# A change to a kernel

A Trainium2 kernel in Tile. Each change is traced through the code before it is run; then its result is given, and at the end why.

## The inputs

The reference program's inputs, by name, type and shape:

~~~text
x: float32 [8, 112, 512]
ctx_2048: float32 [8, 375, 512]
L0_attn_W_Q: float32 [16, 128, 512]
L0_attn_W_K: float32 [16, 128, 512]
L0_attn_W_V: float32 [16, 128, 512]
L0_attn_W_O: float32 [16, 512, 128]
L0_xattn_Wq: float32 [512, 512]
L0_xattn_Wg: float32 [512, 512]
L0_xattn_bg: float32 [512]
L0_xattn_Wkv: float32 [1024, 512]
L0_xattn_Wo: float32 [512, 512]
L0_ffn_router_weight: float32 [8, 512]
L0_ffn_router_bias: float32 [8]
L0_ffn_gate_up_proj: float32 [8, 512, 1024]
L0_ffn_gate_up_proj_bias: float32 [8, 1024]
L0_ffn_down_proj: float32 [8, 512, 512]
L0_ffn_down_proj_bias: float32 [8, 512]
~~~

## The kernel

This version passes the check below. Parts that the changes do not touch are left out, as marked.

~~~python
import itertools
import math
from contextlib import ExitStack
import concourse.bass as bass
import concourse.tile as tile
from concourse import mybir
from concourse._compat import with_exitstack
from concourse.masks import make_block_diagonal, make_identity
F32 = mybir.dt.float32
AF = mybir.ActivationFunctionType
I32 = mybir.dt.int32
U32 = mybir.dt.uint32
ALU = mybir.AluOpType
AX = mybir.AxisListType
ET = mybir.EngineType
ORDERED = {ET.PE, ET.DVE, ET.Activation, ET.SP}
P = 128
B, S, D = 8, 112, 512
T = B * S
NT = T // P
HALF = T // 2
C = D // P
NH, DH = 16, 128
G = 4
SC, NSC = 125, 3
XH = 32
E, I = 8, 512
W = 516
XF, XD, XS, XK = 512, 513, 514, 515
NB = T // P
NQ = 4
HB = P // 2
LISTS = (
    (4, slice(0, 1)),
    (5, slice(1, 3)),
    (6, slice(3, 5)),
    (NT, slice(5, 10)),
    (NT, slice(10, 18)),
)
EARLY, PAIRED, STEPS = 5, 13, 18
LISTED = [*range(EARLY), *range(10, 18), *range(EARLY, 10)]
SPREAD = 2
LATE = 5
LANES = [(s % NQ,) for s in range(EARLY)]
LANES += [((1, 2), (3, 0))[s % 2] for s in range(PAIRED - EARLY)]
LANES += [(1,), (2,), (3,), (0,), (1,)]
LN_EPS = 1e-5
X_EPS = 1e-6
ALPHA, LIMIT = 1.702, 7.0
@with_exitstack
def decoder_layer(ctx: ExitStack, tc: tile.TileContext, t_in: dict, out: bass.AP):
    nc = tc.nc
    const = ctx.enter_context(tc.tile_pool(name="const", bufs=1))
    keep = ctx.enter_context(tc.tile_pool(name="keep", bufs=1))
    wts = ctx.enter_context(tc.tile_pool(name="wts", bufs=1))
    small = ctx.enter_context(tc.tile_pool(name="small", bufs=4))
    dram = ctx.enter_context(
        tc.tile_pool(name="dram", bufs=1, space=bass.MemoryType.DRAM)
    )
    psum = ctx.enter_context(
        tc.tile_pool(name="psum", bufs=4, space=bass.MemoryType.PSUM)
    )
    def bank(name: str, tag: str = "mm"):
        return psum.tile([P, 512], F32, tag=tag, name=name)
    slab = [wts.tile([P, C, 512], F32, name=f"slab{i}") for i in range(9)]
    def weights(which: str, i: int, at: int):
        w = slab[at]
        nc.sync.dma_start(out=w.rearrange("p c n -> p (c n)"), in_=t_in[which][i])
        return w
    xe = keep.tile([P, NT, W], F32, tag="xn", name="xn")
    xn = xe[:, :, :D]
    wv1, wv2 = slab[0], slab[1]
    tiles = (0, 1, 3, 4, 5, 2, 6)
    def load_tile(t: int, engine=nc.sync):
        engine.dma_start(out=xn[:, t, :], in_=t_in["x"][t * P : (t + 1) * P, :])
    def load_half(w, i: int, half: int):
        at = slice(half * (C // 2), (half + 1) * (C // 2))
        nc.sync.dma_start(
            out=w[:, at, :].rearrange("p c n -> p (c n)"),
            in_=t_in["wv"][i][:, at.start * 512 : at.stop * 512],
        )
    load_tile(0, nc.scalar)
    for half in range(2):
        load_half(wv1, 0, half)
    for t in tiles[1:3]:
        load_tile(t)
    for half in range(2):
        load_half(wv2, 1, half)
    for t in tiles[3:]:
        load_tile(t)
    ident = const.tile([P, P], F32, name="ident")
    make_identity(nc, ident)
    bdmask = const.tile([P, P], F32, name="bdmask")
    make_block_diagonal(nc, bdmask, XH)
    eps = const.tile([P, 1], F32, name="eps")
    nc.vector.memset(eps, LN_EPS)
    def counting(name: str, shape, pattern):
        c = const.tile(shape, F32, name=name)
        nc.gpsimd.iota(
            c,
            pattern=pattern,
            base=0,
            channel_multiplier=0,
            allow_small_or_imprecise_dtypes=True,
        )
        return c
    before = const.tile([P, P], F32, name="before")
    nc.gpsimd.memset(before, 1.0)
    nc.gpsimd.affine_select(
        out=before,
        in_=before,
# ... lines 112 to 117 left out
    allones = const.tile([P, P], F32, name="allones")
# ... lines 119 to 125 left out
    pairs_ = const.tile([P, (PAIRED - EARLY) // 2, 2, E], F32, name="place_paired")
    for half in range(2):
        nc.gpsimd.iota(
            pairs_[half * HB : (half + 1) * HB],
            pattern=[[1, (PAIRED - EARLY) // 2], [PAIRED - EARLY, 2], [0, E]],
            base=half * (PAIRED - EARLY) // 2,
            channel_multiplier=0,
            allow_small_or_imprecise_dtypes=True,
        )
    place.append(pairs_.rearrange("p i q e -> p (i q) e"))
    upto = counting("upto", [P, NT + 1, E], [[0, NT + 1], [T, E]])
    store = dram.tile([(E * NB + 1) * P, W], F32, name="store")
    parts = dram.tile([2 * T + P, D], F32, name="parts")
    blank = slab[8].rearrange("p c n -> p (c n)")[:, :W]
    nc.vector.memset(blank, 0.0)
    nc.gpsimd.iota(
        blank[:, XK : XK + 1],
        pattern=[[0, 1]],
# ... lines 144 to 151 left out
    gubs = dram.tile([E, 2 * I], F32, name="gubs")
    def turn_biases():
        ps = bank("gubps", "aux")
        nc.tensor.transpose(ps[: 16 * C, :P], gub, ident)
        nc.scalar.copy(gubT, ps[: 16 * C, :P])
        nc.scalar.dma_start(
            out=gubs.rearrange("e (r p) -> (e r) p", p=P), in_=gubT
        )
    def clear(n: int):
        if n < E:
            part = store[n * T : (n + 1) * T, :].rearrange("(b p) w -> p b w", p=P)
            nc.sync.dma_start(
                out=part, in_=blank.unsqueeze(1).broadcast_to([P, NB, W])
            )
        else:
            nc.sync.dma_start(out=store[E * T :, :], in_=blank)
            nc.sync.dma_start(
                out=parts.rearrange("(n p) d -> p n d", p=P),
                in_=blank[:, :D].unsqueeze(1).broadcast_to([P, 2 * NT + 1, D]),
            )
    def transposing(xT, name: str, tiles=range(NT)):
        for t in tiles:
            ps = bank(f"{name}_ps{t}")
            for c in range(C):
# ... lines 176 to 178 left out
            src = ps.rearrange("p (c n) -> p c n", c=C)
            if t % 2 or t and tiles != range(NT):
                nc.scalar.copy(xT[:, :, t * P : (t + 1) * P], src)
            else:
                nc.vector.tensor_copy(xT[:, :, t * P : (t + 1) * P], src)
            yield t
    closing = const.tile([P, 4, NT + LATE], F32, name="closing")
    def closing_stats(i: int, x):
        st = small.tile([P, 6], F32, tag="st", name=f"st_close_{i}")
        nc.vector.bn_stats(st, x)
        nc.vector.bn_aggr(closing[:, 0:2, i], st)
    def closing_roots(a: int, b: int):
        rstd = closing[:, 2, a:b]
        nc.scalar.activation(rstd, closing[:, 1, a:b], AF.Sqrt, bias=eps)
        yield
        nc.vector.reciprocal(rstd, rstd)
        nc.vector.scalar_tensor_tensor(
            closing[:, 3, a:b], closing[:, 0, a:b], -1.0, rstd, ALU.mult, ALU.mult
        )
    def closing_scale(i: int, x, by_act: bool):
        off, rstd = closing[:, 3, i : i + 1], closing[:, 2, i : i + 1]
        if by_act:
            nc.scalar.activation(x, x, AF.Identity, scale=rstd, bias=off)
        else:
            nc.vector.tensor_scalar(x, x, rstd, off, ALU.mult, ALU.add)
    def layernorm(t: int, name: str):
        st = small.tile([P, 6], F32, tag="st", name=f"st_{name}_{t}")
        nc.vector.bn_stats(st, xn[:, t, :])
        mv = small.tile([P, 2], F32, tag="mv", name=f"mv_{name}_{t}")
        nc.vector.bn_aggr(mv, st)
        sd = small.tile([P, 1], F32, tag="sd", name=f"sd_{name}_{t}")
        nc.scalar.activation(sd, mv[:, 1:2], AF.Sqrt, bias=eps)
        rstd = small.tile([P, 1], F32, tag="rstd", name=f"rstd_{name}_{t}")
        nc.vector.reciprocal(rstd, sd)
        nc.vector.tensor_scalar(
            xn[:, t, :], xn[:, t, :], mv[:, 0:1], rstd, ALU.subtract, ALU.mult
        )
    def feature_map(dst, ps, tmp):
        nc.vector.tensor_scalar_min(tmp, ps, 0.0)
        nc.scalar.activation(tmp, tmp, AF.Exp)
        nc.vector.scalar_tensor_tensor(dst, ps, 0.0, tmp, ALU.max, ALU.add)
    def project_and_add(aT, w, tag: str, tiles=range(NT), of="mm"):
        for t in tiles:
            ps = bank(f"{tag}_{t}", of)
            for c in range(C):
                nc.tensor.matmul(
                    ps,
                    aT[:, c, t * P : (t + 1) * P],
                    w[:, c, :],
                    start=(c == 0),
                    stop=(c == C - 1),
                )
            if of != "mm":
                yield
            nc.vector.tensor_add(xn[:, t, :], xn[:, t, :], ps)
            yield t
    xT = keep.tile([P, C, T], F32, tag="xT", name="x0T")
    turned = transposing(xT, "x0T", tiles)
    with tc.tile_pool(name="att", bufs=2) as att:
        low, high = slice(0, C // 2), slice(C // 2, C)
        xs = keep.tile([P, 4, C // 2, HALF], F32, tag="big", name="xs", bufs=2)
        zT = keep.tile([P, G, T], F32, tag="big", name="zT", bufs=2)
# ... lines 241 to 243 left out
        v_buf = [att.tile([S, B, 512], F32, name=f"v{i}", bufs=1) for i in range(2)]
        def combine_tokens(a: int, b: int, xs=xs):
            b11, b12 = xT[:, low, a:b], xT[:, low, HALF + a : HALF + b]
            b21, b22 = xT[:, high, a:b], xT[:, high, HALF + a : HALF + b]
            s1, s2, s3, s4 = (xs[:, i, :, a:b] for i in range(4))
            nc.vector.tensor_sub(s1, b12, b11)
            nc.vector.tensor_sub(s2, b22, s1)
            nc.vector.tensor_sub(s3, b22, b12)
            nc.vector.tensor_sub(s4, b21, s2)
        def combine_weights(out, w1, w2):
            nc.gpsimd.tensor_add(out[:, 0], w2[:, low], w2[:, high])
            nc.gpsimd.tensor_sub(out[:, 1], out[:, 0], w1[:, low])
            nc.gpsimd.tensor_sub(out[:, 2], w1[:, low], w2[:, low])
            nc.gpsimd.tensor_sub(out[:, 3], w1[:, high], out[:, 1])
        def seven(
            name: str, tag: str, w1, w2, ws, cols, turned_: bool, c11, c12, c21, c22, xs=xs, ends=ends
        ):
            x = [xs[:, i, :, cols] for i in range(4)]
            b11, b21, b22 = xT[:, low, cols], xT[:, high, cols], xT[:, high, HALF:]
            b22 = b22[:, :, cols]
            rows, n = (S, 512) if turned_ else (P, HALF)
            def product(ps, a, b_, start: bool):
                for c in range(C // 2):
                    l, r = (b_, a) if turned_ else (a, b_)
                    nc.tensor.matmul(
                        ps[:rows, :n],
                        l[:, c, :],
                        r[:, c, :],
                        start=start and c == 0,
                        stop=c == C // 2 - 1,
                        skip_group_check=not start,
                    )
            e1, e2 = ends[:rows, 0, :n], ends[:rows, 1, :n]
            pa, pb, pc = (bank(f"{name}{i}", tag) for i in "abc")
            u, r, q = (ps[:rows, :n] for ps in (pa, pb, pc))
            product(pa, w1[:, low], b11, True)
            nc.scalar.copy(e1, u)
            product(pb, w1[:, high], b21, True)
            nc.vector.tensor_add(c11, e1, r)
            if turned_:
                yield
            product(pa, ws[1], x[1], False)
            nc.scalar.copy(e2, u)
# ... lines 287 to 289 left out
            nc.vector.tensor_add(c22, e1, q)
            yield
            product(pa, w2[:, high], x[3], False)
            nc.scalar.copy(c21, u)
            yield
            product(pc, ws[3], b22, False)
            nc.vector.tensor_add(c12, e2, q)
# ... lines 297 to 314 left out
        def project_qk(h: int, wq, wk, qk):
            hl = slice(h % G * DH, (h % G + 1) * DH)
            ws = att.tile([P, 4, C // 2, DH], F32, tag="ws", name=f"ws_{h}")
            combine_weights(ws, wq[:, :, hl], wk[:, :, hl])
            q, k = (att.tile([P, T], F32, tag=n, name=f"{n}_{h}") for n in "qk")
            qk.update(q=q, k=k)
            yield from seven(
                f"qk_{h}",
                "mm",
# ... lines 324 to 333 left out
        def patterns(h: int, qk):
            pats = []
            for half in range(2):
                ps = bank(f"sps_{h}_{half}", "aux")
                for i in range(4):
                    rows = slice((half * 4 + i) * S, (half * 4 + i + 1) * S)
                    nc.tensor.matmul(
                        ps[:S, i * S : (i + 1) * S],
                        qk["q"][:, rows],
                        qk["k"][:, rows],
                        start=True,
                        stop=True,
                    )
                p = att.tile([S, 4, S], F32, tag="p", name=f"p_{h}_{half}", bufs=4)
# ... lines 348 to 352 left out
                )
                nc.gpsimd.affine_select(
                    out=p,
                    in_=p,
# ... lines 357 to 362 left out
                nm = small.tile([S, 4], F32, tag="nm", name=f"nm_{h}_{half}")
# ... lines 364 to 366 left out
                rs = small.tile([S, 4], F32, tag="rs", name=f"rs_{h}_{half}")
# ... lines 368 to 372 left out
        def mix(h: int, pats):
            hl, v = h % G, v_buf[h // G % 2]
            for half, p in enumerate(pats):
# ... lines 376 to 380 left out
                pT = att.tile([S, HALF], F32, tag="pT", name=f"pT_{h}_{half}")
                nc.scalar.copy(pT, pps[:S, :HALF])
                yield
                zps = bank(f"zps_{h}_{half}", "aux")
                for i in range(4):
# ... lines 386 to 394 left out
                )
                yield
        def combine_values(w1, w2, at, engine=nc.vector):
            ws = [slab[i].rearrange("p (a c) n -> p a c n", a=2)[:, a] for i in at for a in (0, 1)]
            nc.vector.tensor_add(ws[0], w2[:, low], w2[:, high])
            nc.vector.tensor_sub(ws[1], ws[0], w1[:, low])
            engine.tensor_sub(ws[2], w1[:, low], w2[:, low])
            yield ws
            nc.vector.tensor_sub(ws[3], w1[:, high], ws[1])
        with tc.manual_schedule(engines=ORDERED):
# ... lines 405 to 412 left out
            turn(2)
            rest = combine_values(wv1, wv2, (2, 3), nc.gpsimd)
            next(rest)
            next(first_values[1])
# ... lines 417 to 430 left out
        for h in range(NH + 1):
# ... lines 432 to 454 left out
            if h < NH:
                pats = patterns(h, qk)
            if h % G == 0 and h:
                if h == 2 * G:
                    (ws,) = combine_values(wv1, wv2, (0, 3))
# ... lines 460 to 465 left out
    rw = const.tile([P, C, E], F32, name="rw")
    nc.scalar.dma_start(out=rw.rearrange("p c e -> p (c e)"), in_=t_in["rw"])
    rb = const.tile([P, E], F32, name="rb")
    nc.scalar.dma_start(out=rb, in_=t_in["rb"].partition_broadcast(P))
    rows = const.tile([P, NT, 2], I32, name="rows")
    nc.gpsimd.iota(
        xe[:, :, XK],
        pattern=[[P, NT]],
        base=0,
        channel_multiplier=1,
        allow_small_or_imprecise_dtypes=True,
    )
    def route(t: int):
        x2T = tokens[:, NQ * W + 2 * D :].rearrange("p (c n) -> p c n", c=C)
        ps = bank(f"x2T_ps{t}", "aux")
        for c in range(C):
            nc.tensor.transpose(
                ps[:, c * P : (c + 1) * P], xn[:, t, c * P : (c + 1) * P], ident
            )
        nc.scalar.copy(x2T.rearrange("p c n -> p (c n)"), ps)
        yield
        lps = bank(f"lps_{t}", "aux")
        for c in range(C):
            nc.tensor.matmul(
                lps[:, :E], x2T[:, c, :], rw[:, c, :], start=(c == 0), stop=(c == C - 1)
            )
        def piece(name: str, n: int, dtype=F32):
            return small.tile([P, n], dtype, tag=name, name=f"{name}_{t}")
        lg = piece("lg", E)
        nc.vector.tensor_add(lg, lps[:, :E], rb)
        m8 = piece("m8", 8)
        nc.vector.max(m8, lg)
        i8 = piece("i8", 8, U32)
        nc.vector.max_index(i8, m8, lg)
        i2 = piece("i2", 2)
        nc.vector.tensor_copy(i2, i8[:, :2])
        first, both = piece("first", E), piece("both", E)
        nc.vector.tensor_scalar(first, expert, i2[:, 0:1], None, ALU.is_equal)
        nc.vector.scalar_tensor_tensor(
            both, expert, i2[:, 1:2], first, ALU.is_equal, ALU.add
        )
        yield
        if t < LISTS[2][0] - 1:
            yield
        cps = bank(f"cps_{t}", "aux")
        nc.tensor.matmul(cps[:, :E], before, both, start=True, stop=True)
        nc.tensor.matmul(cps[:, E : 2 * E], allones, both, start=True, stop=True)
        at = piece("at", E)
        nc.vector.tensor_add(at, cps[:, :E], upto[:, t, :])
        nc.vector.tensor_add(upto[:, t + 1, :], cps[:, E : 2 * E], upto[:, t, :])
        where = piece("where", 2 * E)
        nc.vector.tensor_mul(where[:, :E], at, first)
        nc.vector.tensor_mul(where[:, E:], at, both)
        w2 = piece("w2", 2)
        nc.vector.tensor_reduce(
            w2, where.rearrange("p (k e) -> p k e", k=2), AX.X, ALU.add
        )
        nc.vector.tensor_copy(rows[:, t, 0:1], w2[:, 0:1])
        nc.vector.tensor_sub(rows[:, t, 1:2], w2[:, 1:2], w2[:, 0:1])
        d = piece("d", 1)
        nc.vector.tensor_sub(d, m8[:, 1:2], m8[:, 0:1])
        ex = piece("ex", 2)
        nc.scalar.activation(ex[:, 1:2], d, AF.Exp)
        nc.vector.tensor_scalar_add(ex[:, 0:1], ex[:, 1:2], 1.0)
        nc.vector.reciprocal(ex[:, 0:1], ex[:, 0:1])
        nc.vector.tensor_copy(xe[:, t, XF : XF + 1], i2[:, 0:1])
        nc.vector.tensor_mul(xe[:, t, XS : XS + 1], ex[:, 1:2], ex[:, 0:1])
        nc.vector.tensor_sub(xe[:, t, XD : XD + 1], ex[:, 0:1], xe[:, t, XS : XS + 1])
        for k in range(2):
            put = nc.gpsimd.indirect_dma_start(
                out=store,
                out_offset=bass.IndirectOffsetOnAxis(ap=rows[:, t, k : k + 1], axis=0),
                in_=xe[:, t, :],
                in_offset=None,
            )
            if t + k:
                tc.declare_no_dep(put.ins, group="puts", reason="rows differ")
            tc.add_to_no_dep_group("puts", put.ins)
    es = const.tile([P, STEPS], F32, name="es")
    eb = const.tile([P, 3, STEPS], I32, name="eb")
    taken = const.tile([P, len(LISTS) + 1, E + 1], F32, name="taken")
    nc.vector.memset(taken, 0.0)
    jumps = [const.tile([P, E], F32, name=f"jump_{i}") for i in range(len(LISTS))]
    ends_ = [const.tile([P, E + 1], F32, name=f"ends_{i}") for i in range(len(LISTS))]
    for x in ends_:
        nc.vector.memset(x[:, 0:1], 0.0)
    totals = {}
    def list_blocks(i: int):
        t, steps = LISTS[i]
        n = steps.stop - steps.start
        last = i == len(LISTS) - 1
        of_expert = 2 * NB if last else NB
        had = taken[:, i, :]
        def each(name: str):
            return const.tile([P, E], F32, name=f"{name}_{i}")
        def per_step(e_row):
            return e_row.unsqueeze(1).broadcast_to([P, n, e_row.shape[1]])
        if not last:
            begun = first_rows if t == NT else first_rows[:, :, 2::2]
            cmp = const.tile([P, *begun.shape[1:]], F32, name=f"cmp_{i}")
            nc.vector.tensor_tensor(
                cmp,
                upto[:, t, :].unsqueeze(2).broadcast_to(begun.shape),
                begun,
                ALU.is_gt if t == NT else ALU.is_ge,
            )
            total = each("total")
            nc.vector.tensor_reduce(total, cmp[:, :, 1::2] if t == NT else cmp, AX.X, ALU.add)
            if t == NT:
                totals["halves"] = each("halves")
                nc.vector.tensor_reduce(totals["halves"], cmp, AX.X, ALU.add)
# ... lines 577 to 587 left out
        past = const.tile([P, n, E], F32, name=f"past_{i}")
# ... lines 589 to 594 left out
        blk = const.tile([P, n], F32, name=f"blk_{i}")
        nc.vector.tensor_reduce(blk, place[i], AX.X, ALU.add)
        if not last:
            got = each("got")
            nc.vector.scalar_tensor_tensor(
# ... lines 600 to 603 left out
        )
        if not last:
            nc.vector.scalar_tensor_tensor(
                taken[:, i + 1, :E], ends_[i][:, 1:], float(n), got, ALU.min, ALU.subtract
            )
        def changed(now, then, half=None):
            on = slice(0, P) if half is None else slice(half * HB, (half + 1) * HB)
            a, b = es[on, now], es[on, then]
            nc.vector.tensor_tensor(
                eb[on, 2, now], a, b.broadcast_to(a.shape), ALU.not_equal
            )
# ... lines 615 to 621 left out
    side = ctx.enter_context(tc.tile_pool(name="side", bufs=1))
    tokens = side.tile([P, NQ * W + 3 * D], F32, name="tokens")
    xblk = [tokens[:, i * W : (i + 1) * W] for i in range(NQ)]
    chains = []
    def tick():
        for chain in list(chains):
            if next(chain, "done") == "done":
                chains.remove(chain)
    def settle(n: int):
        while len(chains) > n:
            tick()
    with tc.tile_pool(name="cross", bufs=2) as cr:
        wk, wv = weights("wkv", 0, 6), weights("wkv", 1, 7)
        wkvs = [
            slab[i].rearrange("p (a c) n -> p a c n", a=2)[:, a] for i in (4, 5) for a in (0, 1)
        ]
        nc.gpsimd.tensor_add(wkvs[0], wv[:, low], wv[:, high])
        nc.gpsimd.tensor_sub(wkvs[1], wkvs[0], wk[:, low])
        nc.gpsimd.tensor_sub(wkvs[2], wk[:, low], wv[:, low])
        nc.gpsimd.tensor_sub(wkvs[3], wk[:, high], wkvs[1])
        bg = const.tile([P, C], F32, name="bg")
        nc.sync.dma_start(out=bg, in_=t_in["bg"])
        contexts = {}
        keys_of = [cr.tile([SC, NSC, 512], F32, name=f"kf{i}", bufs=1) for i in range(2)]
        values = [
            cr.tile([SC, NSC, NH, XH + 1], F32, name=f"values{i}", bufs=1) for i in range(2)
        ]
        for v in values:
            nc.gpsimd.memset(v[:, :, :, XH:], 1.0)
        def load_context(b: int):
            cT = cr.tile([P, C, SC * NSC], F32, tag="cT", name=f"cT_{b}")
            nc.sync.dma_start(
                out=cT, in_=t_in["ctxT"][b].rearrange("(c p) s -> p c s", p=P)
            )
            contexts[b] = cT
# ... lines 657 to 664 left out
        def make_room(of_sums, of_ends):
            room["sums"] = [
                of_sums[:, i * 8 * SC : (i + 1) * 8 * SC].rearrange(
                    "p (a c n) -> p a c n", a=4, c=C // 2
                )
                for i in range(2)
            ]
            room["ends"] = [of_ends[:SC, i * 512 : (i + 1) * 512] for i in range(2)]
        def blocks_of(n: int):
            one, two = (contexts[b][:, :, sc * SC : (sc + 1) * SC] for b, sc in pairs[n])
            return one[:, low], two[:, low], one[:, high], two[:, high]
        def prepare_pair(n: int):
            if n < len(pairs):
                b11, b12, b21, b22 = blocks_of(n)
                t = room["sums"][n % 2]
                nc.gpsimd.tensor_sub(t[:, 0], b12, b11)
                nc.gpsimd.tensor_sub(t[:, 1], b22, t[:, 0])
                nc.gpsimd.tensor_sub(t[:, 2], b22, b12)
                nc.gpsimd.tensor_sub(t[:, 3], b21, t[:, 1])
        def project_pair(n: int):
            b11, _, b21, b22 = blocks_of(n)
# ... lines 686 to 688 left out
            def grouped(x):
                return x.rearrange("p (h e) -> p h e", h=NH)
            def product(ps, x, w, start: bool):
                for c in range(C // 2):
                    nc.tensor.matmul(
                        ps,
                        x[:, c, :],
                        w[:, c, :],
                        start=start and c == 0,
                        stop=c == C // 2 - 1,
                        skip_group_check=not start,
                    )
            def mapped(k, name: str):
                tmp = cr.tile([SC, 512], F32, tag="tmp", name=f"{name}_{n}")
                nc.vector.tensor_scalar_min(tmp, k, 0.0)
                nc.scalar.activation(tmp, tmp, AF.Exp)
                nc.vector.scalar_tensor_tensor(k, k, 0.0, tmp, ALU.max, ALU.add)
# ... lines 706 to 712 left out
            if n != 1:
                prepare_pair(n + 1)
            yield
            product(pa, t[:, 1], wkvs[1], False)
            nc.scalar.copy(e2, pa)
            product(pc, t[:, 0], wkvs[0], True)
            nc.vector.tensor_add(k2, e2, pc)
            mapped(k1, "one")
            yield
            product(pa, t[:, 2], wkvs[2], False)
            nc.scalar.copy(e1, pa)
# ... lines 724 to 729 left out
        def summarize(b: int):
            kf, vs = keys_of[b % 2], values[b % 2]
            bdkv = cr.tile([P, C, P], F32, tag="bdkv", name=f"bdkv_{b}")
            bdks = cr.tile([P, C, P], F32, tag="bdks", name=f"bdks_{b}")
# ... lines 734 to 759 left out
        def attend(b: int, bdkv, bdks, qf, gate):
            rows = slice(b * S, (b + 1) * S)
            dps = bank(f"dps_{b}", "aux")
            nps = bank(f"nps_{b}", "aux")
            for ps, w in ((dps, bdks), (nps, bdkv)):
                for g in range(C):
                    nc.tensor.matmul(
                        ps[:, g * S : (g + 1) * S],
                        w[:, g, :],
                        qf[:, g, rows],
                        start=True,
                        stop=True,
                    )
            z = cr.tile([P, C, S], F32, tag="z", name=f"z_{b}")
# ... lines 774 to 776 left out
            nc.vector.tensor_mul(zf, zf, nps[:, : C * S])
            nc.vector.tensor_mul(gate[:, :, rows], gate[:, :, rows], z)
        load_context(0)
        load_context(1)
# ... lines 781 to 790 left out
        ws = [ws[:, i].rearrange("p (a c n) -> p a c n", a=4, c=C // 2) for i in range(2)]
        group = [slice(g * P, (g + 1) * P) for g in range(C)]
        for g in range(2):
            combine_weights(ws[g], wxq[:, :, group[g]], wxg[:, :, group[g]])
        x1s = tokens[:, : 4 * T].rearrange("p (a c n) -> p a c n", a=4, c=C // 2)
        x1ends = slab[2].rearrange("p c n -> p (c n)")[:, 1024:].rearrange(
            "p (i n) -> p i n", i=2
        )
        xT = keep.tile([P, C, T], F32, tag="xT", name="x1T")
        for _ in transposing(xT, "x1T"):
            pass
        qf = keep.tile([P, C, T], F32, tag="big", name="qf", bufs=2)
        gate = keep.tile([P, C, T], F32, tag="big", name="gate", bufs=2)
        combine_tokens(0, HALF, x1s)
        halves_ = slice(0, HALF), slice(HALF, T)
        for g in range(C):
            for _ in seven(
                f"xqg_{g}",
                "mm",
                wxq[:, :, group[g]],
                wxg[:, :, group[g]],
                [ws[g % 2][:, i] for i in range(4)],
                slice(0, HALF),
# ... lines 814 to 822 left out
            if g + 2 < C:
                combine_weights(ws[g % 2], wxq[:, :, group[g + 2]], wxg[:, :, group[g + 2]])
            for half, cols in enumerate(halves_):
                tmp = cr.tile([P, HALF], F32, tag="tmp", name=f"qt_{g}_{half}")
# ... lines 827 to 833 left out
        biases = keep.tile([P, NQ, 2 * I], F32, tag="xT", name="biases")
# ... lines 835 to 838 left out
        nc.vector.memset(biases[:, 0, :], 0.0)
        nc.gpsimd.memset(more_biases, 0.0)
        blocks = store.rearrange("(n p) w -> n p w", p=P)
        halves = store.rearrange("(n p) w -> n p w", p=HB)
        inside = "clamped where it is computed"
        def listed(what: int, s: int, half: int, engine, most: int):
            return nc.values_load(
                eb[half * HB : half * HB + 1, what, LISTED[s] : LISTED[s] + 1],
                engines=[engine],
                min_val=0,
                max_val=most,
                skip_runtime_bounds_check_because=inside,
            )
        def part_of(s: int, i: int):
            paired = len(LANES[s]) > 1
            if s >= PAIRED:
                return slice(0, P), LANES[s][0] in (0, 2)
            return (slice(i * HB, (i + 1) * HB) if paired else slice(0, P)), i
        experts_of = {}
        def fetch_inner(s: int, parts_=None, of=(0, 1)):
            chosen = experts_of.setdefault(s, {})
            parts_ = range(len(LANES[s])) if parts_ is None else parts_
            for i in parts_:
                if i in chosen:
                    continue
                _, half = part_of(s, i)
                e = listed(0, s, half, ET.SP, E - 1)
                chosen[i] = e, listed(2, s, half, ET.SP, 1) if s >= EARLY else None
            for k in of:
                n = ("wg", "wu")[k]
                for i in parts_:
                    e, cond = chosen[i]
                    nc.sync.dma_start(
                        out=slab[3 * LANES[s][i] + k].rearrange("p c n -> p (c n)"),
                        in_=t_in[n][bass.ds(e, 1)].rearrange("o p n -> (o p) n"),
                        cond=cond,
                    )
        def fetch_down(s: int, parts_=None):
            for i in range(len(LANES[s])) if parts_ is None else parts_:
                e, cond = experts_of[s][i]
                nc.sync.dma_start(
                    out=slab[3 * LANES[s][i] + 2].rearrange("p c n -> p (c n)"),
                    in_=t_in["wd"][bass.ds(e, 1)].rearrange("o p n -> (o p) n"),
                    cond=cond,
                )
        flat = biases.rearrange("p q n -> p (q n)")
        def inner_bias(s: int):
            return flat[:, s % 3 * 2 * I : (s % 3 + 1) * 2 * I]
        def down_bias(s: int):
            at = s % 2 * D
            if s % 4 < 2:
                return flat[:, 6 * I + at : 6 * I + at + D]
            return more_biases[:, at : at + D]
        def fetch_biases(s: int, queue=nc.scalar, engine=ET.Activation):
            for i in range(len(LANES[s])):
                on, half = part_of(s, i)
                e = listed(0, s, half, engine, E - 1)
                for to, of in ((inner_bias(s), gubs), (down_bias(s), t_in["db"])):
                    to_ = to[on] if s < SPREAD or s >= STEPS - SPREAD else to[on.start : on.stop : XH]
                    queue.dma_start(
                        out=to_, in_=of[bass.ds(e, 1), :].broadcast_to(to_.shape)
                    )
        def spread_biases(s: int):
            if s < SPREAD or s >= STEPS - SPREAD:
                return
            for b in (inner_bias(s), down_bias(s)):
                nc.vector.stream_shuffle(b, b, [0] * XH)
        def fetch_tokens(s: int):
            xb = xblk[s % len(xblk)]
            paired = len(LANES[s]) > 1
            for i in range(len(LANES[s])):
# ... lines 910 to 912 left out
                else:
                    to, of = xb, blocks
                nc.gpsimd.dma_start(
                    out=to, in_=of[bass.ds(n, 1)].rearrange("o p w -> (o p) w")
                )
            return xb
        def close(t: int):
            added = project_and_add(gate, wxo, "xops", (t,), "aux")
            next(added)
            if t == NT - 2:
                yield
            next(added)
            layernorm(t, "ln2")
            yield
            if t < LISTS[2][0] - 1:
                yield
            yield from route(t)
            for i, (n, steps_) in enumerate(LISTS):
                if t == n - 1:
                    if i == 3:
                        yield
                    list_blocks(i)
                    if i == 0:
# ... lines 936 to 943 left out
        nums = const.tile([P, STEPS], I32, name="nums")
        keys = const.tile([P, STEPS], F32, name="keys")
        others = const.tile([P, LATE], I32, name="others")
        def transposed_block(name: str, src, pool, tag: str):
            ps = bank(f"{name}_ps", "aux")
            for c in range(C):
                nc.tensor.transpose(
                    ps[:, c * P : (c + 1) * P], src[:, c * P : (c + 1) * P], ident
                )
            out = pool.tile([P, C, P], F32, tag=tag, name=name)
            nc.scalar.copy(out.rearrange("p c n -> p (c n)"), ps)
            return out
        def start(s: int, *home):
            xb = ahead_x.pop(0)
            st = {"x": xb, "bias": inner_bias(s)}
            st["bT"] = transposed_block(f"bT_{s}", xb, *home)
            nc.vector.tensor_copy(keys[:, s : s + 1], xb[:, XK : XK + 1])
            st["first"] = small.tile([P, 1], F32, tag="is_first", name=f"is_first_{s}")
            nc.vector.tensor_tensor(
                st["first"], xb[:, XF : XF + 1], es[:, LISTED[s] : LISTED[s] + 1], ALU.is_equal
            )
            st["score"] = small.tile([P, 1], F32, tag="score", name=f"score_{s}")
            nc.vector.scalar_tensor_tensor(
                st["score"],
                xb[:, XD : XD + 1],
                st["first"],
                xb[:, XS : XS + 1],
                ALU.mult,
                ALU.add,
            )
            st["num"] = nums[:, s : s + 1]
            nc.vector.scalar_tensor_tensor(
                st["num"], st["first"], float(T), xb[:, XK : XK + 1], ALU.mult, ALU.add
            )
            st["late"] = s - (STEPS - LATE)
            if st["late"] >= 0:
                at = small.tile([P, 1], F32, tag="other_at", name=f"other_at_{s}")
                nc.vector.scalar_tensor_tensor(
                    at, st["first"], -float(T), xb[:, XK : XK + 1], ALU.mult, ALU.add
                )
                st["other"] = others[:, st["late"] : st["late"] + 1]
                nc.vector.tensor_scalar(
                    st["other"], at, float(T), float(2 * T), ALU.add, ALU.min
                )
            return st
        def parts_of(s: int):
            n = P // len(LANES[s])
            return [(slice(i * n, (i + 1) * n), q) for i, q in enumerate(LANES[s])]
        def products(s: int, st, k: int, chunks=range(C)):
            if chunks[0] == 0:
                st["ps", k] = bank(f"gups_{s}_{k}")
            ps = st["ps", k]
            for c in chunks:
                for rows_, q in parts_of(s):
                    nc.tensor.matmul(
                        ps[rows_],
                        st["bT"][:, c, rows_],
                        slab[3 * q + k][:, c, :],
                        start=(c == 0),
                        stop=(c == C - 1),
                    )
# ... lines 1005 to 1007 left out
        for b in range(B):
# ... lines 1009 to 1013 left out
            else:
# ... lines 1015 to 1017 left out
                for s in range(SPREAD):
                    fetch_biases(s, nc.sync, ET.SP)
                sums = summarize(b)
                tick()
                products(0, steps[0], 0)
                attend(b, *sums, qf, gate)
                tick()
                products(0, steps[0], 1, range(2))
                tick()
                products(0, steps[0], 1, range(2, C))
                steps.append(start(1, cr, "bdkv"))
                settle(0)
                last = close(NT - 1)
                next(last)
                chains.append(last)
                products(1, steps[1], 0)
                tick()
                products(1, steps[1], 1, range(2))
                continue
            next(work, None)
            tick()
            sums = summarize(b)
            tick()
            if next(work, 0) is None:
                tick()
            attend(b, *sums, qf, gate)
            tick()
            if next(work, 0) is None:
                tick()
            if b == B - 2:
                steps = [start(0, side, "bT")]
            if 0 < b < B - 1:
                chains.append(close(b - 1))
                if b == B - 2:
                    tick()
            for _ in work:
                tick()
            if b == B - 3:
                tick()
            if b + 3 < B:
                load_context(b + 3)
    with tc.tile_pool(name="moe", bufs=2, reuse_waits="tile") as moe:
        for tag in ("bT", "aT"):
            for i in range(2):
                moe.tile([P, C, P], F32, tag=tag, name=f"{tag}_{-1 - i}")
        slab.extend(
            moe.tile([P, C, 512], F32, name=f"slab{i}", bufs=1) for i in range(9, 12)
        )
        sums = keep.tile([P, C, T], F32, tag="big", name="sums", bufs=2)
        sums = sums.rearrange("p c n -> p (c n)")
        seconds = keep.tile([P, NT, D], F32, tag="big", name="seconds", bufs=2)
        def project(s: int, st, k: int, parts=(0, 1)):
            if 0 not in parts:
                a = st["u"]
            if s > 1:
                products(s, st, k, range(2, C) if (s, k) == (2, 1) else range(C))
            if 0 in parts:
                ps = st["ps", k]
                a = moe.tile([P, I], F32, tag=f"gu{k}", name=f"gu_{s}_{k}", bufs=2 - k)
                nc.vector.tensor_add(a, ps, st["bias"][:, k * I : (k + 1) * I])
                if k == 0:
                    nc.vector.tensor_scalar_min(a, a, LIMIT)
                    st["g"] = a
                else:
                    nc.vector.tensor_scalar(a, a, LIMIT, -LIMIT, ALU.min, ALU.max)
                    st["u"] = a
            if k and 1 in parts:
                nc.vector.scalar_tensor_tensor(
                    st["g"], st["g"], st["score"], st["sg"], ALU.mult, ALU.mult
                )
                nc.vector.scalar_tensor_tensor(
                    st["g"], a, 1.0, st["g"], ALU.add, ALU.mult
                )
        def gate_sigmoid(s: int, st):
            sg = st["sg"] = moe.tile([P, I], F32, tag="sg", name=f"sg_{s}", bufs=1)
            nc.scalar.activation(sg, st["g"], AF.Sigmoid, scale=ALPHA)
        def down(s: int, st):
            ps = st["begun"] if s == STEPS - 1 else bank(f"yps_{s}", "aux")
            for c in range(C):
                for rows_, q in parts_of(s):
                    nc.tensor.matmul(
                        ps[rows_],
                        st["aT"][:, c, rows_],
                        slab[3 * q + 2][:, c, :],
                        start=(c == 0 and s < STEPS - 1),
                        stop=(c == C - 1),
                    )
            y = st["y"] if s < STEPS - 1 else st["sum"]
            nc.vector.tensor_add(y, y, ps)
            if s < STEPS - 2:
                nc.gpsimd.indirect_dma_start(
                    out=parts,
                    out_offset=bass.IndirectOffsetOnAxis(ap=st["num"], axis=0),
                    in_=y,
                    in_offset=None,
                )
            if s == STEPS - LATE - 1:
                gather(steps[s + 1])
            if s == STEPS - 3:
                for late in steps[STEPS - LATE + 1 :]:
                    gather(late)
        def begin_result(s: int):
            st = steps[s]
            y = st["y"] = moe.tile([P, D], F32, tag="y", name=f"y_{s}", bufs=5)
            bias = down_bias(s)
            nc.scalar.activation(bias, bias, AF.Copy, scale=st["score"])
            nc.scalar.activation(y, st["x"][:, :D], AF.Copy, scale=st["first"])
            nc.gpsimd.tensor_add(y, y, bias)
        def add_own(s: int):
            nc.vector.tensor_add(steps[s]["sum"], steps[s]["sum"], steps[s]["y"])
        def gather(st):
            st["sum"] = sums[:, st["late"] * D : (st["late"] + 1) * D]
            nc.gpsimd.indirect_dma_start(
                out=st["sum"],
                out_offset=None,
                in_=parts,
                in_offset=bass.IndirectOffsetOnAxis(ap=st["other"], axis=0),
            )
        def write(st):
            i = st["late"]
            put = nc.gpsimd.indirect_dma_start(
                out=out,
                out_offset=bass.IndirectOffsetOnAxis(ap=places[:, i : i + 1], axis=0),
                in_=st["sum"],
                in_offset=None,
                bounds_check=T - 1,
                oob_is_err=False,
            )
            if i:
                tc.declare_no_dep(put.ins, group="late", reason="rows differ")
            tc.add_to_no_dep_group("late", put.ins)
        def close_tiles():
            for t in range(NT):
                nc.vector.tensor_add(xn[:, t, :], xn[:, t, :], seconds[:, t, :])
                closing_stats(t, xn[:, t, :])
                if t in (0, 2, 4):
                    yield
            yield
            for _ in closing_roots(0, NT):
                pass
            for t in range(NT):
                closing_scale(t, xn[:, t, :], True)
                nc.sync.dma_start(out=out[t * P : (t + 1) * P, :], in_=xn[:, t, :])
        def at_close(s: int):
            return NT + s - (STEPS - LATE)
        def stats_of(s: int):
            closing_stats(at_close(s), steps[s]["sum"])
        def end_steps(*several, by_act=()):
            for _ in closing_roots(at_close(several[0]), at_close(several[-1]) + 1):
                pass
            for s in several:
                closing_scale(at_close(s), steps[s]["sum"], s in by_act)
                write(steps[s])
        again = small.tile([P, LATE], F32, tag="again", name="again", bufs=1)
        nc.vector.memset(again, 0.0)
        places = small.tile([P, LATE], I32, tag="places", name="places", bufs=1)
        diag = sums[:, LATE * D + 4 * P : LATE * D + 5 * P]
        def find_again(j: int):
            a = STEPS - LATE
            n = j - a
            ps = bank(f"keys_{j}", "aux")
            nc.tensor.matmul(ps[:, :P], allones, diag, start=True, stop=True)
            same = sums[:, LATE * D : LATE * D + n * P].rearrange("p (i k) -> p i k", i=n)
            nc.vector.tensor_tensor(
                same,
                ps[:, :P].unsqueeze(1).broadcast_to([P, n, P]),
                keys[:, a:j].unsqueeze(2).broadcast_to([P, n, P]),
                ALU.is_equal,
            )
            twice = small.tile([P, LATE], F32, tag="twice", name=f"twice_{j}")
            nc.vector.tensor_reduce(twice[:, :n], same, AX.X, ALU.add)
            nc.vector.tensor_add(again[:, :n], again[:, :n], twice[:, :n])
            if j == STEPS - 1:
                nc.vector.scalar_tensor_tensor(
                    places, again, float(T + P), keys[:, a:], ALU.mult, ALU.add
                )
                steps[j]["same"] = same[:, n - 1, :]
        def fetch_next(s: int, fetch):
            todo = {}
            for q in LANES[s]:
                n = next((n for n in range(s + 1, STEPS) if q in LANES[n]), None)
                if n is not None:
                    todo.setdefault(n, []).append(LANES[n].index(q))
            for n in sorted(todo):
                fetch(n, sorted(todo[n]))
        for s in range(STEPS + 1):
            st = steps[s] if s < STEPS else None
            before_ = steps[s - 1] if s else None
            if s == 0:
                fetch_inner(3)
            if st:
                project(s, st, 0)
                if s == 0:
                    project(s, st, 1, (0,))
                if s < STEPS - 1:
                    tick()
                if s == 0:
                    products(1, steps[1], 1, range(2, C))
                if s == 2:
                    products(2, st, 1, range(2))
            if before_:
                before_["aT"] = transposed_block(f"aT_{s - 1}", before_["g"], moe, "aT")
            if s and s + 1 < STEPS:
                steps.append(start(s + 1, moe, "bT"))
            if st:
                gate_sigmoid(s, st)
                begin_result(s)
                if s == STEPS - 1:
                    root = small.tile([P, 1], F32, tag="sd", name="root")
                    nc.scalar.activation(root, eps, AF.Sqrt)
                if s + len(xblk) < STEPS:
                    ahead_x.append(fetch_tokens(s + len(xblk)))
            if s == STEPS:
                two = steps[STEPS - 2]
                ps = before_["begun"] = bank("yps_last", "aux")
                nc.tensor.matmul(ps, before_["same"], two["y"], start=True, stop=False)
                three = range(STEPS - LATE, STEPS - 2)
                settle(0)
                for i in three[1:]:
                    add_own(i)
                    stats_of(i)
                add_own(STEPS - 2)
                end_steps(*three, by_act=three)
                add_own(STEPS - 1)
                stats_of(STEPS - 2)
            if s + 1 < STEPS:
                if s + 2 < STEPS:
                    fetch_biases(s + 2)
                if s + 1 > STEPS - LATE:
                    nc.vector.tensor_scalar_mul(diag, ident, keys[:, s + 1 : s + 2])
                if s == 2:
                    settle(0)
            if st:
                project(s, st, 1, (0, 1) if s else (1,))
                tick()
                if s == 0:
                    fetch_down(2)
                    fetch_down(3)
                if s == 2:
                    fetch_inner(EARLY)
                elif s != 1:
                    fetch_next(s, fetch_inner)
            if 0 < s < STEPS - 1:
                spread_biases(s + 1)
            if before_:
                down(s - 1, before_)
            if STEPS - LATE <= s < STEPS - 1:
                find_again(s + 1)
            if s == STEPS - 1:
                add_own(STEPS - LATE)
                stats_of(STEPS - LATE)
            if before_ and s < STEPS - 2:
                if s == STEPS - 3:
                    chains.append(close_tiles())
                tick()
            if before_:
                fetch_next(s - 1, fetch_down)
                if s == PAIRED:
                    for t in range(NT):
                        for k, to in ((1, xn), (0, seconds)):
                            nc.sync.dma_start(
                                out=to[:, t, :],
                                in_=parts[k * T + t * P : k * T + (t + 1) * P, :],
                            )
            if s == STEPS:
                stats_of(STEPS - 1)
                end_steps(STEPS - 2, STEPS - 1)
def _blocks(a):
    n = a.shape[0]
    return a.reshape(n, C, P, 512).transpose(0, 2, 1, 3).reshape(n, P, C * 512)
def _laid_out(i):
    def columns(a):
        return a.reshape(D, -1, 512).transpose(1, 0, 2)
    w_q, w_k, w_v = (
        i[f"L0_attn_W_{n}"].reshape(NH * DH, D).transpose(1, 0) for n in "QKV"
    )
    gu, gub = i["L0_ffn_gate_up_proj"], i["L0_ffn_gate_up_proj_bias"]
    return {
        "x": i["x"].reshape(T, D),
        "ctxT": i["ctx_2048"].transpose(0, 2, 1),
        "wq": _blocks(columns(w_q)),
        "wk": _blocks(columns(w_k)),
        "wv": _blocks(columns(w_v)),
        "wo": _blocks(i["L0_attn_W_O"].transpose(0, 2, 1).reshape(NH // G, G * DH, D)),
        "wkv": _blocks(columns(i["L0_xattn_Wkv"].transpose(1, 0))),
        "wxq": _blocks(i["L0_xattn_Wq"].transpose(1, 0)[None]),
        "wxg": _blocks(i["L0_xattn_Wg"].transpose(1, 0)[None]),
        "wxo": _blocks(i["L0_xattn_Wo"].transpose(1, 0)[None]),
        "bg": i["L0_xattn_bg"].reshape(C, P).transpose(1, 0),
        "rw": i["L0_ffn_router_weight"].reshape(E, C, P).transpose(2, 1, 0).reshape(P, C * E),
        "rb": i["L0_ffn_router_bias"],
        "wg": _blocks(gu[:, :, 0::2]),
        "wu": _blocks(gu[:, :, 1::2]),
        "gub": gub.reshape(E, C, P, 2).transpose(2, 0, 3, 1).reshape(P, E * 2 * C),
        "wd": _blocks(i["L0_ffn_down_proj"]),
        "db": i["L0_ffn_down_proj_bias"],
    }
def kernel(**inputs):
    import numpy as _np
    import concourse.bacc as _bacc
    from concourse.bass_utils import run_bass_kernel_spmd as _run
    nc = _bacc.Bacc("TRN2", target_bir_lowering=False, num_devices=1)
    arrays, args = {}, {}
    for name, a in _laid_out({k: _np.asarray(v) for k, v in inputs.items()}).items():
        a = _np.ascontiguousarray(a)
        arrays[f"in_{name}_dram"] = a
        args[name] = nc.dram_tensor(
            f"in_{name}_dram", a.shape, mybir.dt.from_np(a.dtype), kind="ExternalInput"
        ).ap()
    out = nc.dram_tensor("out_dram", (T, D), F32, kind="ExternalOutput").ap()
    with tile.TileContext(nc) as tc:
# ... lines 1329 to 1332 left out
~~~

## The check

Each version is built for the chip and then run in the instruction-level simulator with its race detector on. The run must end, and the outputs must be finite and agree with the reference within bounds. A version can fail by a data race, a semaphore race, a deadlock, NaN or inf, wrong values, a read of memory that it has not written, or a refusal by the build. The simulator fills memory that was never written with NaN and refuses most reads of bytes that still belong to an earlier tile. Tile gives a tile its slot at its first write; tiles of one tag take their slots in the order in which the code first writes them, while other ready work may be reordered; a deadlock over slots is found when the kernel is built.

## Change 1, to the kernel above

~~~diff
--- before.py
+++ after.py
@@ -1105,12 +1105,14 @@
             y = st["y"] if s < STEPS - 1 else st["sum"]
             nc.vector.tensor_add(y, y, ps)
             if s < STEPS - 2:
-                nc.gpsimd.indirect_dma_start(
+                put = nc.gpsimd.indirect_dma_start(
                     out=parts,
                     out_offset=bass.IndirectOffsetOnAxis(ap=st["num"], axis=0),
                     in_=y,
                     in_offset=None,
                 )
+                if s >= PAIRED:
+                    tc.declare_no_dep(put.ins, group="tiles", reason="rows not used")
             if s == STEPS - LATE - 1:
                 gather(steps[s + 1])
             if s == STEPS - 3:
@@ -1275,10 +1277,11 @@
                 if s == PAIRED:
                     for t in range(NT):
                         for k, to in ((1, xn), (0, seconds)):
-                            nc.sync.dma_start(
+                            load = nc.sync.dma_start(
                                 out=to[:, t, :],
                                 in_=parts[k * T + t * P : k * T + (t + 1) * P, :],
                             )
+                            tc.add_to_no_dep_group("tiles", load.ins)
             if s == STEPS:
                 stats_of(STEPS - 1)
                 end_steps(STEPS - 2, STEPS - 1)
~~~

### Trace

1. Hunk by hunk.
 - `down`: the scatter of `y` into `parts` is now named `put`. For `s >= PAIRED` (13) it is declared free of dependency on group "tiles".
 - Iteration `s == PAIRED`: each of the 14 `nc.sync.dma_start` loads from `parts` into `xn` or `seconds` is named `load` and joins "tiles".
 - No tag, bank, shape or index is altered. The memory concerned is the DRAM tile `parts`, 2T+P = 1920 rows (T = 896).

2. Which scatters are affected? The scatter stands under `if s < STEPS - 2`, so s runs 0..15, and the declaration takes 13, 14 and 15. `down(s - 1, before_)` runs one iteration later, so these are emitted in iterations 14, 15 and 16. The loads are emitted in iteration 13, after `down(12, ...)`. The group therefore has 14 members before the first declaration. The new `put` in `down` is local, like the one in `write`, and every use follows its assignment.

3. Does any producer edge get lost? Scatters 0..12 precede the loads and carry no declaration, so the loads still wait for them. `gather(steps[13])`, emitted in `down(12)`, reads `parts` outside the group, so scatter 13 remains behind that gather. The gathers for steps 14..17 are emitted in `down(15)` after scatters 13, 14 and 15 and are outside the group too. Those reads stay ordered.

4. Which edge is removed? The load-before-scatter edge, a write after a read. Loads cover `parts[k * T + t * P : k * T + (t + 1) * P, :]`: k=0,t=0 is rows 0..127; k=0,t=3 is 384..511; k=1,t=6 is 1664..1791. Together they cover rows 0..1791, each once. Scatter 13 writes rows `nums[:, 13]` = first * 896 + key. A real token has key 0..895, so its row lies in 0..1791 and is inside a load's range. The reason text says "rows not used", which does not say that the rows differ. The overlap is of the same bytes.

5. Does another chain order loads before scatter 13? Scatter 13 needs `y`, from `begin_result(13)`, and the DVE add of `ps` in `down(13)`. That bank comes from PE reading `aT` and slab 5 (lane 1). Slab 5 was refilled for step 13 by `fetch_next(11, fetch_down)` in iteration 12, before the loads. In iteration 14, `fetch_next(14, fetch_inner)` finds no later user of lane 2, and the step 17 down fetch follows `down(13)`. None of these waits for `load`.

6. Do readers of `xn` or `seconds` supply the order? They are in `close_tiles`, appended at `s == STEPS - 3` = 15 and first ticked there. Scatter 13 (iteration 14) and scatter 14 (emitted in iteration 15 before that tick) have no such predecessor. Scatter 15 follows a DVE add which waits for tile 0 at most, not tile 6. So for 13 and 14 the chain is absent.

7. Can queues supply it? Loads are on SP and scatters on GpSimd. The Trainium skill states that nothing orders DMAs across the 16 engines and that only a completion semaphore gives order. Fourteen loads of 128 x 512 x 4 = 262144 bytes may well be in flight, though time is no proof either way.

8. Do the racing bytes matter for values? Steps 13..17 are the late steps; their tokens get a full sum by `gather` and are written to `out` by `write`, with duplicates pushed past `bounds_check=T - 1` by `again`. `close_tiles` stores all rows first, and the tile stores and late writes are not in a common group, so their order stays. A late token's row read old, new or torn is replaced at the end. Values look safe, and old contents are finite as `clear` fills `parts`.

9. Weighing. Values, NaN, deadlock (an edge is only removed) and build rules show no fault. What remains is an unordered read and write of the same `parts` bytes. It is present on every schedule as far as ordering goes for scatters 13 and 14. The earlier groups "puts" and "late" are declared on rows that truly differ, so they do not show that a declaration silences the detector over a real overlap. Whether it does is not shown by the printed lines. The forecast is a data race on `parts` between a tile load and scatter 13, with a benign pass the alternative.

Verdict before the run: it fails with a data race (chance of passing: 36 in 100).

### Result

The version failed with a data race.

~~~text
RaceCondition: Single-core race (core 0)
READ(parts_129) without proper synchronization with prior op WRITE(parts_129) that updates DMASW6_49 to 112, but this READ only waited on DMASW6_49 >= 96. Both are SDMA packets (numbered per (queue, engine) ring, over the whole run, in the order their producers registered them): prior is packet #54 on SWDGE queue 0 (qPoolDynamic) engine 0; current is packets on HWDGE queue of SP (qSPDynamicHW) engines 0,1,2,3,4,5,6,7,8,9,10,11,12,13,14,15 (#114 on engine 0): different DMA queues, and nothing but a waited semaphore orders packets across queues. Remedy: wait the earlier DMA's semaphore before is [cut]
Prior Instruction I-5396 :  PL DMACopy wait:S[DVE_49]>=974 out=[dt.float32@parts_129_set:[[512, 1920], [1, 512]]] in=[dt.float32@y_13_5261_set:[[512, 128], [1, 512]], dt.int32@nums_2486_set+13:[[18, 128], [1, 1]], R[Pool_last_index_5394]] queue=qPoolDynamic mode=Copy oob_is_err=True cce_op=AluOpType.bypass single_packet=False ant_dge_precooked=False  update:S[DMASW6_49]+=16
Current Instruction I-5325 :  SP DMACopy wait:S[DMASW6_49]>=16 out=[dt.float32@xn_81_set+1548:[[3612, 128], [1, 512]]] in=[dt.float32@parts_129_set+655360:[[512, 128], [1, 512]]] queue=qSPDynamicHW mode=Copy oob_is_err=True cce_op=AluOpType.bypass single_packet=False ant_dge_precooked=True  update:S[DMAHW4_49]+=16
~~~

## Why change 1 failed

Another version passed the same check. Against the failing version:

~~~diff
--- before.py
+++ after.py
@@ -522,6 +522,8 @@
         )
         nc.vector.tensor_copy(rows[:, t, 0:1], w2[:, 0:1])
         nc.vector.tensor_sub(rows[:, t, 1:2], w2[:, 1:2], w2[:, 0:1])
+        if t == NT - 1:
+            yield
         d = piece("d", 1)
         nc.vector.tensor_sub(d, m8[:, 1:2], m8[:, 0:1])
         ex = piece("ex", 2)
@@ -1111,8 +1113,10 @@
                     in_=y,
                     in_offset=None,
                 )
+                if s > PAIRED:
+                    tc.declare_no_dep(put.ins, group="parts", reason="rows differ")
                 if s >= PAIRED:
-                    tc.declare_no_dep(put.ins, group="tiles", reason="rows not used")
+                    tc.add_to_no_dep_group("parts", put.ins)
             if s == STEPS - LATE - 1:
                 gather(steps[s + 1])
             if s == STEPS - 3:
@@ -1207,6 +1211,9 @@
             before_ = steps[s - 1] if s else None
             if s == 0:
                 fetch_inner(3)
+            if s == 1:
+                before_["aT"] = transposed_block(f"aT_{s - 1}", before_["g"], moe, "aT")
+                tick()
             if st:
                 project(s, st, 0)
                 if s == 0:
@@ -1217,7 +1224,7 @@
                     products(1, steps[1], 1, range(2, C))
                 if s == 2:
                     products(2, st, 1, range(2))
-            if before_:
+            if before_ and s > 1:
                 before_["aT"] = transposed_block(f"aT_{s - 1}", before_["g"], moe, "aT")
             if s and s + 1 < STEPS:
                 steps.append(start(s + 1, moe, "bT"))
@@ -1277,11 +1284,10 @@
                 if s == PAIRED:
                     for t in range(NT):
                         for k, to in ((1, xn), (0, seconds)):
-                            load = nc.sync.dma_start(
+                            nc.sync.dma_start(
                                 out=to[:, t, :],
                                 in_=parts[k * T + t * P : k * T + (t + 1) * P, :],
                             )
-                            tc.add_to_no_dep_group("tiles", load.ins)
             if s == STEPS:
                 stats_of(STEPS - 1)
                 end_steps(STEPS - 2, STEPS - 1)
~~~

The change puts the 14 `parts` loads in group "tiles" and declares the scatters of steps 13 to 15 free of that group. This drops the edge that made each such scatter wait until the loads had read. The message shows the result: I-5396, the scatter of `y_13`, raises DMASW6_49 to 112. I-5325, a load issued on SP, had waited only for 96, yet came after that write. Its offset 655360 / 512 is row 1280 = 896 + 3·128, and +1548 = 3·516, so it is k=1, t=3. The scatter's target pattern spans all 1920 rows.

The deciding rule is in the message and the Trainium skill: DMAs on different queues are ordered only by a waited completion semaphore. The reason text "rows not used" claims no disjointness.

Hunk 5 takes the loads out of the group. Hunk 2 replaces the declaration, so scatters 14 and 15 are exempt only against other members of "parts", the late scatters. The scatters then wait for the loads again, as before the change; against this race that is a cure. Whether padding rows differ between those scatters is not printed.

On a chip the overlap is equally unordered. The late rows appear to be overwritten by `write`, so harm to the output is unclear and not run.

The trace in hindsight. Steps 4 and 5 decided it: the loads cover rows 0..1791, where scatter 13's tokens land, and no printed chain orders the two. Step 6 is false in "waits for tile 0 at most, not tile 6". `close_tiles` yields after tiles 0, 2 and 4; one tick falls in iteration 15 and two in iteration 16 before `down(15)`, so in code order the adds of tiles 0 to 4 precede scatter 15's add. Tile 6 is still absent, and scatters 13 and 14 are unaffected. The message settles step 9's doubt: the declaration did not silence the detector over this pair. Step 8's claim that values stay safe is not run. No second fault was named.

To carry over. When a DMA write is declared independent of a group of DMA reads of the same DRAM tile, compute the rows of both sides. If they overlap, look for another waited semaphore between the two queues, even where the bytes read are thought to be unused.
